# A change to a kernel

A Trainium2 kernel in Tile. Each change is traced through the code before it is run; then its result is given, and at the end why.

## The inputs

From the reference program:

~~~python
kernel_name = 'mk_seq_preln_d1_jaxref_r8_71c02e'
~~~

The reference program's inputs, by name, type and shape:

~~~text
L0_attn_x: float32 [2, 1024, 256]
L0_attn_q_kernel: float32 [256, 256]
L0_attn_k_kernel: float32 [256, 64]
L0_attn_v_kernel: float32 [256, 64]
L0_attn_out_kernel: float32 [256, 256]
L0_ffn_gate_w: float32 [60, 256]
L0_ffn_shared_gate_w: float32 [1, 256]
L0_ffn_w13: float32 [60, 352, 256]
L0_ffn_w2: float32 [60, 256, 176]
L0_ffn_se_gate_up_w: float32 [1408, 256]
L0_ffn_se_down_w: float32 [256, 704]
~~~

## The kernel

This version passes the check below. Parts that the changes do not touch are left out, as marked.

~~~python
from contextlib import ExitStack
import concourse.bass as bass
import concourse.tile as tile
from concourse import mybir
from concourse.masks import make_identity
from concourse._compat import with_exitstack
F32 = mybir.dt.float32
BF16 = mybir.dt.bfloat16
I32 = mybir.dt.int32
AF = mybir.ActivationFunctionType
ALU = mybir.AluOpType
AX = mybir.AxisListType
PSUM = bass.MemoryType.PSUM
P = 128
B, T, C = 2, 1024, 256
NT = B * T // P
TPB = T // P
NH, NKV, H = 16, 4, 16
G = NH // NKV
CC = C // P
QB = 512
NQ = T // QB
E, I = 60, 176
ISH = 704
NC2 = -(-ISH // P)
TOPK = 4
IB = I - P
W1C = 2 * P + 64 + IB
LN_EPS = 1e-5
RMS_EPS = 1e-6
FB = 512
RB = 4
CAPS = [208, 208, 208, 200, 192, 186, 182, 178, 176, 174, 172, 170, 168, 166, 164, 162, 160, 158]
CAPS += [156, 154, 154, 152, 150, 148, 146, 146, 144, 142, 142, 140, 140, 138, 138, 136, 136, 134]
CAPS += [128] * 24
CAP = max(CAPS)
SP = CAP // 2
ES = NT * P
OB = -(-(ES - min(CAPS)) // P)
SLT, TOK = C, C + TOPK
def first_of(cap):
    return -(-cap // 16) * 8
XA = 4
WA = 8
XR = C + 16
NEWTON = 3
PACE = mybir.DependencyInfo(mybir.DependencyClass.Sync, mybir.DependencyReason.SCHED_ONLY)
NONE = 1e6
# ... lines 49 to 65 left out
):
# ... lines 67 to 69 left out
    def pool(name, bufs, side="left", space=None):
        kw = {"side": side} if space is None else {"space": space}
        s = ExitStack()
        return s.enter_context(tc.tile_pool(name=name, bufs=bufs, reuse_waits="tile", **kw)), s
    const = ctx.enter_context(tc.tile_pool(name="const", bufs=1, side="left"))
    small = ctx.enter_context(tc.tile_pool(name="small", bufs=4, side="left"))
    wpool = ctx.enter_context(tc.tile_pool(name="wpool", bufs=WA, side="left"))
    acc = const.tile([P, NT, C], F32, name="acc")
    ident = const.tile([P, P], F32, name="ident")
    wgate_sb = const.tile([P, CC, E + 1], F32, name="wgate_sb")
    dram = ctx.enter_context(tc.tile_pool(name="dram", bufs=1, space=bass.MemoryType.DRAM))
    xg = dram.tile([E * ES + 2 * P, XR], F32, name="xg")
    yt = dram.tile([TOPK * NT * P, C], F32, name="yt")
    def row_stats(src, mv, i):
        st = small.tile([P, nc.vector.BN_STATS_DIM], F32, tag="st", name=f"st{i}")
        nc.vector.bn_stats(st, src)
        nc.vector.bn_aggr(mv, st)
    def rsqrt_of(dst, v):
        dims = list(v.shape)
        kind = "".join(str(n) for n in dims[1:])
        y = small.tile(dims, F32, tag=f"rs_y{kind}", name="rs_y")
        t = small.tile(dims, F32, tag=f"rs_t{kind}", name="rs_t")
# ... lines 92 to 100 left out
    share = const.tile([P, P], F32, name="share")
    nc.gpsimd.memset(share, 1.0 / C)
    tables = const.tile([P, 1], F32, name="tables")
    nc.scalar.activation(tables, share[:, 0:1], AF.Exp)
    make_identity(nc, ident)
    ends_of, ends_s = pool("ends", 1, "right")
    att, att_s = pool("att", 1, "right")
    pj, pj_s = pool("pj", 2, "right")
    xT_sb = pj.tile([P, CC, NT * P], F32, name="xT_sb", bufs=1)
    wqkv_sb = pj.tile([P, CC, NH * H + 2 * NKV * H], F32, name="wqkv_sb", bufs=1)
# ... lines 111 to 115 left out
    rope_sb = pj.tile([P, TPB, 2 * H], F32, name="rope_sb", bufs=1)
    nc.scalar.dma_start(rope_sb, rope)
    odd_sb = const.tile([P, 1], I32, name="odd_sb")
    nc.sync.dma_start(odd_sb, odd)
    wout_sb = ends_of.tile([P, G // 2, C], F32, name="wout_sb")
    nc.sync.dma_start(wout_sb, wout)
    nc.sync.dma_start(wgate_sb, wgate.rearrange("(c p) n -> p c n", p=P))
    tri_sb = const.tile([P, P + 2 * E], F32, name="tri_sb")
    nc.sync.dma_start(tri_sb, tri)
    room_sb = const.tile([E, 1], F32, name="room_sb")
# ... lines 126 to 131 left out
    kpad = [pj.tile([P, RB, H + NKV * 2 * H], F32, name=f"kpad{i}", bufs=1) for i in range(2)]
    vaug = att.tile([P, NT, NKV, 3 * H], F32, name="vaug")
# ... lines 134 to 136 left out
    void = pj.tile([SP, 2, XR], F32, name="void", bufs=1)
# ... lines 138 to 140 left out
        rows = xg[e * ES : e * ES + CAP, :].rearrange("(t p) c -> p t c", p=SP)
        nc.sync.dma_start(rows, void)
    zero = pj.tile([P, 2, C], F32, name="zero", bufs=1)
    nc.gpsimd.memset(zero, 0.0)
    for i in range(TOPK * NT // 2):
        rows = yt[2 * i * P : 2 * (i + 1) * P, :].rearrange("(t p) c -> p t c", p=P)
        nc.sync.dma_start(rows, zero)
    base = const.tile([P, E], F32, name="base")
    slotid = const.tile([P, E, 2], F32, name="slotid")
    keyrow = const.tile([P, E], F32, name="keyrow")
    keycol = const.tile([E, 1], F32, name="keycol")
    down = const.tile([E, E], F32, name="down")
    expno = const.tile([E, P], F32, name="expno")
    rankno = const.tile([E, 1], F32, name="rankno")
    slot1 = const.tile([P, 1], F32, name="slot1")
    rowno = const.tile([P, OB], F32, name="rowno")
    kplace = const.tile([P, TOPK], F32, name="kplace")
    tokno = const.tile([P, NT], F32, name="tokno")
# ... lines 159 to 177 left out
    tri_b = const.tile([P, P], BF16, name="tri_b")
    nc.gpsimd.tensor_copy(tri_b, tri_sb[:, 0:P])
    ones_b = const.tile([P, P], BF16, name="ones_b")
    nc.gpsimd.memset(ones_b, 1.0)
    ones_f = const.tile([E, P], F32, name="ones_f")
    nc.gpsimd.memset(ones_f, 1.0)
    pad = const.tile([P, RB, 8 - TOPK], F32, name="pad")
    for f in range(8 - TOPK):
        nc.gpsimd.memset(pad[:, :, f : f + 1], -1.0 - f)
    took = const.tile([P, NT, E], BF16, name="took")
    before = const.tile([P, NT + 1, E], BF16, name="before")
    nc.gpsimd.memset(before[:, 0, :], 0.0)
    mv2 = const.tile([P, NT, 2], F32, name="mv2")
    rstd2 = const.tile([P, NT], F32, name="rstd2")
    sg = const.tile([P, NT], F32, name="sg")
    wk = const.tile([P, NT, TOPK], F32, name="wk")
    cnt = const.tile([P, E], F32, name="cnt")
    nblk = const.tile([1, E + 1], I32, name="nblk")
    over = const.tile([P, E], F32, name="over")
    cap0 = const.tile([1, E], I32, name="cap0")
    start = const.tile([P, E], F32, name="start")
    byrank = const.tile([1, E], I32, name="byrank")
    mv = const.tile([P, NT, 2], F32, name="mv")
    ss = const.tile([P, 3, NT], F32, name="ss")
    rqk = const.tile([P, 3, NT], F32, name="rqk")
    qk0, qk0_s = pool("qk0", 1, "left")
    qT = [(qk0, att)[b].tile([P, G // 2, T], F32, name=f"qT{b}") for b in range(B)]
    kT = [(qk0, att)[b].tile([P, 2, T], F32, name=f"kT{b}") for b in range(B)]
# ... lines 206 to 208 left out
    def bank(n, name):
        return ps_misc.tile([P, n], F32, tag="misc", name=name)
    def any_bank(n, name):
        return ps_sc.tile([P, 2 * QB], F32, tag="sc", name=name)[:, 0:n]
    def warm(n):
        to = bank(P, "warm")
        for _ in range(n):
            nc.tensor.matmul(to, lhsT=ident, rhs=ident, start=True, stop=True)
    def center(a, b):
        mean = any_bank(b - a, f"wmean{a}")
        for c in range(CC):
            nc.tensor.matmul(
                mean, lhsT=share, rhs=wqkv_sb[:, c, a:b], start=c == 0, stop=c == CC - 1
            )
        nc.vector.tensor_tensor(
            wqkv_sb[:, :, a:b],
            wqkv_sb[:, :, a:b],
            mean[:, None, :].to_broadcast([P, CC, b - a]),
            ALU.subtract,
        )
    HH = H // 2
    TURNS = ((0, HH, H), (HH, 0, H + HH))
    def project_to(to, i, c0, n):
        for c in range(CC):
            nc.tensor.matmul(
                to,
                lhsT=xT_sb[:, c, i * P : (i + 1) * P],
                rhs=wqkv_sb[:, c, c0 : c0 + n],
                start=c == 0,
                stop=c == CC - 1,
            )
    def variance(tiles):
        for i in tiles:
            row_stats(acc[:, i, :], mv[:, i, :], i)
        of = slice(tiles[0], tiles[-1] + 1)
        nc.vector.tensor_scalar_add(ss[:, 2, of], mv[:, of, 1], LN_EPS)
    def norm(tiles, a, n):
        of = slice(tiles[0], tiles[-1] + 1)
        v = small.tile([P, 3, RB], F32, tag="ms", name=f"ms{tiles[0]}_{a}")[:, 0:n]
        for s in range(n):
            if a + s == 2:
                nc.vector.tensor_copy(v[:, s], ss[:, 2, of])
            else:
                nc.vector.scalar_tensor_tensor(
                    v[:, s],
                    ss[:, 2, of],
                    (RMS_EPS, H * RMS_EPS)[a + s],
                    ss[:, a + s, of],
                    ALU.mult,
                    ALU.add,
                )
        rsqrt_of(rqk[:, a : a + n, of], v)
    def rope_of(tiles):
        return rope_sb[:, tiles[0] % TPB : tiles[0] % TPB + len(tiles), :]
    def key_tiles(n):
        kv = pj.tile([P, RB, 2, NKV, H], F32, tag="kv", bufs=1, name=f"kv{n}")
        k1 = pj.tile([P, RB, NKV, H], F32, tag="k1", bufs=1, name=f"k1_{n}")
        k2 = pj.tile([P, RB, NKV, H], F32, tag="k2", bufs=1, name=f"k2_{n}")
        return kv, k1, k2
    def turn_keys(tiles, uk, k1, k2):
        pos = rope_of(tiles)
        nc.vector.tensor_tensor(
            k1, uk, pos[:, :, None, 0:H].to_broadcast([P, RB, NKV, H]), ALU.mult
        )
        for to, fr, s0 in TURNS:
            nc.vector.tensor_tensor(
                k2[:, :, :, to : to + HH],
                uk[:, :, :, fr : fr + HH],
                pos[:, :, None, s0 : s0 + HH].to_broadcast([P, RB, NKV, HH]),
                ALU.mult,
            )
        pad = kpad[tiles[0] // RB % 2][:, :, H:].rearrange("p t (g w) -> p t g w", g=NKV)
        nc.vector.tensor_add(pad[:, :, :, 0:H], k1, k2)
    def values(tiles, kv):
        for k, i in enumerate(tiles):
            nc.vector.tensor_scalar_mul(
                vaug[:, i].rearrange("p g (w h) -> p g w h", w=3)[:, :, 0:3:2, :],
                kv[:, k, 1][:, :, None, :].to_broadcast([P, NKV, 2, H]),
                rqk[:, 2, i : i + 1],
            )
    def keys(tiles, jj, bank, copy):
        tp = bank(RB * P, f"ktp{tiles[0]}_{jj}").rearrange("p (t n) -> p t n", t=RB)
        for k in range(RB):
            nc.tensor.transpose(
                tp[:, k, :], kpad[tiles[0] // RB % 2][:, k, H - H * jj :][:, 0:P], ident
            )
        c0 = tiles[0] % TPB * P
        copy(
            kT[tiles[0] // TPB][:, jj, c0 : c0 + RB * P], tp.rearrange("p t n -> p (t n)")
        )
    def queries(i, n, q, bank, copy):
        tp = bank(n * (G // 2) * P, f"qtp{i}").rearrange("p (j t n) -> p j t n", j=G // 2, t=n)
        for t in range(n):
            for jp in range(G // 2):
                nc.tensor.transpose(tp[:, jp, t, :], q[:, t, jp * P : (jp + 1) * P], ident)
        c0 = i % TPB * P
        copy(
            qT[i // TPB][:, :, c0 : c0 + n * P], tp.rearrange("p j t n -> p j (t n)")
        )
    def heads(u):
        return u.rearrange("p t (n h) -> p t n h", h=H)
    def project_first():
        tiles = range(RB)
        pos = rope_of(tiles)
        two = [P, 2, NH, H]
        pq = {}
        for k in range(0, RB, 2):
            pq[k] = any_bank(2 * NH * H, f"pq{k}").rearrange("p (t n) -> p t n", t=2)
            for t in range(2):
                project_to(pq[k][:, t], k + t, 0, NH * H)
        variance(tiles)
        t2 = pj.tile([P, RB, NH * H], F32, tag="t2", bufs=1, name="t2_0")
        for k in range(0, RB, 2):
            for t in range(2):
                sq = pj.tile([P, NH * H], F32, tag="sq", bufs=1, name=f"sq{k + t}")
                nc.scalar.activation(
                    sq,
                    pq[k][:, t],
                    AF.Square,
                    scale=(NH * H) ** -0.5,
                    accum_out=ss[:, 0, k + t : k + t + 1],
                )
            of_k = pos[:, k : k + 2]
            q1 = pj.tile([P, 2, NH * H], F32, tag="q1", name=f"q1_{k}")
            nc.vector.tensor_tensor(
                heads(q1), heads(pq[k]), of_k[:, :, None, 0:H].to_broadcast(two), ALU.mult
            )
            for to, fr, s0 in TURNS:
                nc.vector.tensor_tensor(
                    heads(t2[:, k : k + 2])[:, :, :, to : to + HH],
                    heads(pq[k])[:, :, :, fr : fr + HH],
                    of_k[:, :, None, s0 : s0 + HH].to_broadcast([P, 2, NH, HH]),
                    ALU.mult,
                )
            (nc.vector if k else nc.gpsimd).tensor_tensor(
                t2[:, k : k + 2], q1, t2[:, k : k + 2], ALU.add
            )
        pk = any_bank(RB * 2 * NKV * H, "pk0").rearrange("p (t n) -> p t n", t=RB)
        for k in tiles:
            project_to(pk[:, k], k, NH * H, 2 * NKV * H)
        kv, k1, k2 = key_tiles(0)
        nc.scalar.copy(kv.rearrange("p t w g h -> p t (w g h)"), pk)
        for k in tiles:
            sq = pj.tile([P, NKV * H], F32, tag="sqk1", bufs=1, name=f"sqk{k}")
            nc.scalar.activation(
                sq,
                kv[:, k, 0].rearrange("p g h -> p (g h)"),
                AF.Square,
                scale=NKV**-0.5,
                accum_out=ss[:, 1, k : k + 1],
            )
        warm(11)
        turn_keys(tiles, kv[:, :, 0], k1, k2)
        keys(tiles, 0, any_bank, nc.scalar.copy)
        keys(tiles, 1, any_bank, nc.scalar.copy)
        warm(7)
        norm(tiles, 0, 3)
        for k in tiles:
            r = rqk[:, 0, k : k + 1]
            if k < 2:
                nc.vector.tensor_scalar_mul(t2[:, k], t2[:, k], r)
            else:
                nc.scalar.activation(t2[:, k], t2[:, k], AF.Copy, scale=r)
        for k in tiles:
            queries(k, 1, t2[:, k : k + 1], any_bank, (nc.vector.tensor_copy, nc.scalar.copy)[k % 2])
        values(tiles, kv)
    def project(tiles):
        copy = nc.vector.tensor_copy
        set_ = tiles[0] // RB
        of = slice(tiles[0], tiles[-1] + 1)
        b = tiles[0] // TPB
        if b == 1:
            for k in range(0, RB, 2):
                variance(tiles[k : k + 2])
                yield
        pk = bank(RB * 2 * NKV * H, f"pk{set_}").rearrange("p (t n) -> p t n", t=RB)
        for k, i in enumerate(tiles):
            project_to(pk[:, k], i, NH * H, 2 * NKV * H)
        kv, k1, k2 = key_tiles(set_)
        copy(kv.rearrange("p t w g h -> p t (w g h)"), pk)
        uk = kv[:, :, 0]
        of_k = uk.rearrange("p t g h -> p t (g h)")
        def square_keys():
            sq = pj.tile([P, RB, NKV * H], F32, tag="sqk", bufs=1, name=f"sqk{set_}")
            nc.vector.scalar_tensor_tensor(sq, of_k, 1.0 / NKV, of_k, ALU.mult, ALU.mult)
            nc.vector.tensor_reduce(ss[:, 1, of], sq, AX.X, ALU.add)
        if b == 0:
            turn_keys(tiles, uk, k1, k2)
            square_keys()
            variance(tiles)
        else:
# ... lines 400 to 402 left out
            yield
            values(tiles, kv)
            nc.vector.tensor_tensor(
                of_k, of_k, rqk[:, 1, of, None].to_broadcast([P, RB, NKV * H]), ALU.mult
            )
            yield
            turn_keys(tiles, uk, k1, k2)
        yield
        for jj in range(2):
            keys(tiles, jj, bank, copy)
            if b == 0 and jj == 0:
                norm(tiles, 1, 2)
                values(tiles, kv)
            yield
        u = pj.tile([P, RB, NH * H], F32, tag="u", bufs=1, name=f"u{set_}")
        t2 = pj.tile([P, RB, NH * H], F32, tag="t2", bufs=1, name=f"t2_{set_}")
        pos = rope_of(tiles)
        for k in range(0, RB, 2):
            pq = bank(2 * NH * H, f"pq{tiles[k]}").rearrange("p (t n) -> p t n", t=2)
            for t in range(2):
                project_to(pq[:, t], tiles[k + t], 0, NH * H)
            copy(u[:, k : k + 2], pq)
            for t in (k, k + 1):
                sq = pj.tile([P, NH * H], F32, tag="sq", bufs=1, name=f"sq{tiles[t]}")
                nc.vector.scalar_tensor_tensor(
                    sq,
                    u[:, t],
                    1.0 / (NH * H),
                    u[:, t],
                    ALU.mult,
                    ALU.mult,
                    accum_out=ss[:, 0, tiles[t] : tiles[t] + 1],
                )
            for to, fr, s0 in TURNS:
                for t in (k, k + 1):
                    nc.gpsimd.tensor_tensor(
                        heads(t2[:, t : t + 1])[:, 0, :, to : to + HH],
                        heads(u[:, t : t + 1])[:, 0, :, fr : fr + HH],
                        pos[:, t, None, s0 : s0 + HH].to_broadcast([P, NH, HH]),
                        ALU.mult,
                    )
# ... lines 444 to 446 left out
        for k in range(0, RB, 2):
            for t in (k, k + 1):
                i = tiles[t]
                rq = rqk[:, 0, i : i + 1]
                q1 = pj.tile([P, 2, NH * H], F32, tag="q1", name=f"q1_{i}")[:, 0]
                q1 = q1.rearrange("p (n h) -> p n h", h=H)
                nc.vector.scalar_tensor_tensor(
                    q1,
                    heads(u[:, t : t + 1])[:, 0],
                    rq,
                    pos[:, t, None, 0:H].to_broadcast([P, NH, H]),
                    ALU.mult,
                    ALU.mult,
# ... lines 460 to 464 left out
            yield
            queries(tiles[k], 2, t2[:, k : k + 2], bank, copy)
            yield
    def scores(b, qb, jp, jj, s):
        t0, s0 = qb * QB, s * P
        scs = []
        for half in range(2):
            sc = ps_sc.tile([P, 2, QB], F32, tag="sc", name="sc")
            scs.append(sc)
            for gg in range(2):
                r = 32 * (2 * half + gg)
                nc.tensor.matmul(
                    sc[:, gg, :],
                    lhsT=kT[b][r : r + 32, jj, s0 : s0 + P],
                    rhs=qT[b][r : r + 32, jp, t0 : t0 + QB],
                    start=True,
                    stop=True,
                )
        es = []
        exps.clear()
        i = b * TPB + s
        for sc in scs:
            ex = att.tile([P, 2, QB], F32, tag="ex", bufs=4, name="ex")
            exps.append(
                nc.scalar.activation(ex, sc, AF.Exp, scale=rqk[:, 1, i : i + 1] if b == 0 else 1.0)
            )
            es.append(ex)
        return es
    SWAP = [(m + H) % 32 for m in range(32)]
    slow = []
    later = []
    exps = []
    weighs = []
    num = den = None
    def group_end(av, encT, jp, jj):
        nonlocal num, den
        if jj == 0:
            num = ends_of.tile([P, QB], F32, tag="num", bufs=2, name="num")
            den = ends_of.tile([P, QB], F32, tag="den", bufs=2, name="den")
            nc.vector.tensor_copy(num, av)
            slow.append(lambda d=den, n=num: nc.vector.stream_shuffle(d, n, SWAP))
            return
        while slow:
            slow.pop(0)()
        n, d = num, den
        den2 = ends_of.tile([P, QB], F32, tag="den2", bufs=1, name="den2")
        nc.vector.copy_predicated(n, odd_sb.to_broadcast([P, QB]), av)
        nc.vector.stream_shuffle(den2, av, SWAP)
        slow.append(lambda: nc.vector.copy_predicated(d, odd_sb.to_broadcast([P, QB]), den2))
        for c in range(0, QB, P):
            slow.append(lambda c=c: nc.vector.reciprocal(d[:, c : c + P], d[:, c : c + P]))
            if c // P % 2:
                h = slice(c - P, c + P)
                slow.append(lambda h=h: nc.vector.tensor_mul(encT[:, jp, h], n[:, h], d[:, h]))
    def out_step(i, t, encT):
        def step():
            po = bank(2 * C, f"po{i}").rearrange("p (t c) -> p t c", t=2)
            for k in range(2):
                for jp in range(G // 2):
                    nc.tensor.matmul(
                        po[:, k, :],
                        lhsT=encT[:, jp, (t + k) * P : (t + k + 1) * P],
                        rhs=wout_sb[:, jp, :],
                        start=jp == 0,
                        stop=jp == G // 2 - 1,
                    )
            nc.vector.tensor_add(acc[:, i : i + 2, :], po, acc[:, i : i + 2, :])
        return step
    scatters = []
    def route(n, tiles, gap, copy):
        nt = len(tiles)
        of_n = slice(tiles[0], tiles[-1] + 1)
        def rtile(tag, width, bufs=2):
            return rw.tile([P, RB, width], F32, tag=tag, bufs=bufs, name=f"{tag}{n}")[:, 0:nt, :]
        for k, i in enumerate(tiles):
            row_stats(acc[:, i, :], mv2[:, i, :], i)
            if k % 2:
                yield
        v = small.tile([P, nt], F32, tag="var2", name=f"var2_{n}")
# ... lines 544 to 546 left out
        for i in tiles:
# ... lines 548 to 554 left out
            )
        nc.gpsimd.tensor_copy(xs[:, of_n, TOK], tokno[:, of_n])
        yield
        if nt < RB:
            yield
        lg = rtile("lg", E + 1)
        for k in range(0, nt, 2):
            tp = bank(2 * CC * P, f"tp2_{tiles[k]}").rearrange("p (c t n) -> p c t n", c=CC, t=2)
            for t in range(2):
                for c in range(CC):
# ... lines 565 to 583 left out
        nmx = small.tile([P, RB], F32, tag="nmx", name=f"nmx{n}")[:, 0:nt]
# ... lines 585 to 594 left out
        sm = small.tile([P, RB], F32, tag="sm", name=f"sm{n}")[:, 0:nt]
# ... lines 596 to 640 left out
        def send(t, k, behind_of):
            i = tiles[t]
            at_ = const.tile([P, 1], I32, name=f"idx{i}_{k}")
            a = nc.vector.scalar_tensor_tensor(
                at_, a4[:, t, k : k + 1], -1.0, none[:, t, k : k + 1], ALU.add, ALU.add
            )
            if behind_of is not None:
                tc.add_manual_dep(a.ins, behind_of.ins.name, PACE, reason="scatters by turns")
            s = nc.gpsimd.indirect_dma_start(
                out=xg[:, :],
                out_offset=bass.IndirectOffsetOnAxis(ap=at_, axis=0),
                in_=xs[:, i, :],
                in_offset=None,
                bounds_check=E * ES - 1,
                oob_is_err=False,
            )
            if scatters:
                tc.declare_no_dep(s.ins, group="scatter", reason="rows of their own")
            tc.add_to_no_dep_group("scatter", s.ins)
            scatters.append(s)
# ... lines 661 to 663 left out
        def weigh(t, i):
            hit = rw.tile([P, E], F32, tag="hit", name=f"hit{n}")
            for k in range(TOPK):
                nc.vector.scalar_tensor_tensor(
                    hit,
                    slot[:, t, :],
                    at[:, t, k : k + 1],
                    cw[:, t, :],
                    ALU.is_equal,
                    ALU.mult,
                    accum_out=wk[:, i, k : k + 1],
                )
# ... lines 676 to 678 left out
    def count(bank):
# ... lines 680 to 695 left out
        ahead_of = rk.tile([E, E], F32, name="ahead_of")
        nc.vector.tensor_scalar(ahead_of, keyrow[0:E, :], keycol, 1.0, ALU.is_lt, ALU.mult)
        behind_it = rk.tile([E, 1], F32, name="behind_it")
        nc.vector.tensor_reduce(behind_it, ahead_of, AX.X, ALU.add)
        has = rk.tile([E, E], F32, name="has")
        nc.vector.tensor_scalar(has, down, behind_it, 1.0, ALU.is_equal, ALU.mult)
        key["ahead_of"], key["has"] = ahead_of, has
    def ranks(bank):
# ... lines 704 to 709 left out
        rank = rk.tile([P, E], F32, name="rank")
# ... lines 711 to 714 left out
        has_room = rk.tile([E, E], F32, name="has_room")
# ... lines 716 to 720 left out
        caps = rk.tile([P, E], F32, name="caps")
# ... lines 722 to 726 left out
        more = rk.tile([1, E, OB], F32, name="more_b")
# ... lines 728 to 733 left out
        blks = rk.tile([1, E + 1], F32, name="blks")
# ... lines 735 to 738 left out
    def shared(blocks, sw, ps_sg, ps_so):
        def ups(n, hs):
            for m in range(NC2):
                last = m == NC2 - 1
                ps = []
                for part in range(1 if last else 2):
                    p = ps_sg.tile([P, FB], F32, tag=f"sg{part}", name=f"sg{n}_{m}_{part}")
# ... lines 746 to 763 left out
        def downs(n, hs):
            for t in range(FB // P):
                i = n * (FB // P) + t
                po = ps_so.tile([P, C], F32, tag="so", name=f"so{i}")
# ... lines 768 to 781 left out
        ahead = None
        for n in blocks:
            hs = sw.tile([P, NC2, FB], F32, tag="hs", name=f"hs{n}")
# ... lines 785 to 790 left out
    def up(xT, w, h, n, ps_gu, name):
        ab = ps_gu.tile([P, 2, P * 2], F32, tag="gua", name=f"gua{name}")
        ps = {"ga": ab[:, 0, :], "ua": ab[:, 1, :]}
        ps["gub"] = ps_gu.tile([P, P * 2], F32, tag="gub", name=f"gub{name}")
        for part, c0, m in (("ga", 0, P), ("ua", P, P), ("gub", 2 * P, 64 + IB)):
            for c in range(CC):
                nc.tensor.matmul(
                    ps[part][0:m, 0:n],
                    lhsT=w[:, c * W1C + c0 : c * W1C + c0 + m],
                    rhs=xT[:, c, 0:n],
                    start=c == 0,
                    stop=c == CC - 1,
                )
        nc.scalar.activation(h[:, 0, 0:n], ps["ga"][:, 0:n], AF.Silu)
        nc.vector.tensor_mul(h[:, 0, 0:n], h[:, 0, 0:n], ps["ua"][:, 0:n])
        nc.scalar.activation(h[0:IB, 1, 0:n], ps["gub"][64 : 64 + IB, 0:n], AF.Silu)
        nc.vector.tensor_mul(h[0:IB, 1, 0:n], h[0:IB, 1, 0:n], ps["gub"][0:IB, 0:n])
    scattered = []
    def send_back(y, at):
        s = nc.gpsimd.indirect_dma_start(
            out=yt[:, :],
            out_offset=bass.IndirectOffsetOnAxis(ap=at, axis=0),
            in_=y,
            in_offset=None,
            bounds_check=TOPK * NT * P - 1,
            oob_is_err=False,
        )
        if scattered:
            tc.declare_no_dep(s.ins, group="back", reason="rows of their own")
        tc.add_to_no_dep_group("back", s.ins)
        scattered.append(s)
    def place(dst, rows, me, behind=0.0):
        n = rows.shape[0]
        k0 = small.tile([n, 1], F32, tag="k0", name="k0")
        hit = small.tile([n, TOPK], F32, tag="wh", name="wh")
        nc.vector.scalar_tensor_tensor(
            hit, rows[:, SLT : SLT + TOPK], me, kplace[0:n, :], ALU.is_equal, ALU.mult,
            accum_out=k0,
        )
        nc.vector.scalar_tensor_tensor(
            dst, k0, behind, rows[:, TOK : TOK + 1], ALU.add, ALU.add
        )
    n2 = sum(cap > P for cap in CAPS)
    by_4 = [r for k in range(4) for r in range(k, n2, 4)]
    turn_of = [
        r for _, r in sorted(
            [((k + 0.5) / n2, r) for k, r in enumerate(by_4)]
            + [((k + 0.5) / (E - n2), n2 + k) for k in range(E - n2)]
        )
# ... lines 840 to 842 left out
    def expert_at(r):
        if r not in nos:
            nos[r] = nc.values_load(
                byrank[0:1, r : r + 1],
                engines=(mybir.EngineType.SP,),
                min_val=0,
                max_val=E - 1,
            )
        return nos[r]
    def bring(k):
        no = expert_at(turn_of[k])
        w = wpool.tile([P, CC * W1C + 2 * C], F32, tag="w", name=f"w{k}")
        nc.sync.dma_start(w, wexp[bass.ds(no, 1)].rearrange("o p c -> p (o c)"))
        ws.append(w)
    order = [
        (b, qb, jp, jj, s)
# ... lines 859 to 861 left out
        for jj in range(2)
        for s in range(TPB)
    ]
    with tc.manual_schedule(engines={mybir.EngineType.PE}), ExitStack() as both:
        both.enter_context(
            tc.manual_schedule(
                engines={mybir.EngineType.Activation, mybir.EngineType.DVE, mybir.EngineType.Pool}
            )
        )
        warm(5)
        center(0, NH * H)
        center(NH * H, 3 * P)
        project_first()
        late = project(range(RB, TPB))
        R = len(order)
        RQ = R // (B * NQ)
        behind = [(0, late)]
        for k in (2, 3):
            behind.append((0, project(range(k * RB, (k + 1) * RB))))
        ends = []
        def fill(r):
            if ends and ends[0][0] <= r:
                ends.pop(0)[1]()
                return
            while behind and behind[0][0] <= r:
                try:
                    next(behind[0][1])
                    return
                except StopIteration:
                    behind.pop(0)
        encT = av = None
        ahead = scores(*order[0])
        for r, (b, qb, jp, jj, s) in enumerate(order):
            if r == R // B:
# ... lines 896 to 899 left out
                qk0_s.close()
                fc, fc_s = pool("fc", 1, "left")
                xs = fc.tile([P, NT, XR], F32, name="xs")
                nc.gpsimd.memset(xs[:, :, C:XR], 0.0)
                x2T = fc.tile([P, CC, NT * P], F32, name="x2T")
                ws1_sb = fc.tile([P, CC, 2 * ISH], F32, name="ws1_sb")
                nc.sync.dma_start(ws1_sb, ws1.rearrange("(c p) n -> p c n", p=P))
                ws2_sb = fc.tile([P, NC2, C], F32, name="ws2_sb")
                nc.sync.dma_start(ws2_sb, ws2.rearrange("(c p) n -> p c n", p=P))
                rw, rw_s = pool("rw", 2, "left")
                for n in range(B * NQ - 1):
                    tiles = range(n * RB, (n + 1) * RB)
                    behind.append(
                        ((n + 1) * RQ + 8, route(n, tiles, 3, nc.vector.tensor_copy))
                    )
            es = ahead
            if r + 1 < R:
                ahead = scores(*order[r + 1])
            if r != 1 and s < TPB - 1:
                fill(r)
            if jp == 0 and jj == 0 and s == 0:
                encT = ends_of.tile(
                    [P, G // 2, QB], F32, tag="encT", bufs=1, name=f"encT{b}_{qb}"
                )
            if s == 0:
                av = ps_av.tile([P, QB], F32, tag="av", name=f"av{b}_{qb}_{jp}_{jj}")
# ... lines 926 to 953 left out
        def bank(n, name):
            turns[0] += 1
            of = (ps_misc, ps_m2)[turns[0] % 2]
            return of.tile([P, n], F32, tag="misc", name=name)
# ... lines 958 to 961 left out
        rest = [
            route(NT // RB - 1 + k, range(NT - RB + k * h, NT - RB + (k + 1) * h), 1, nc.scalar.copy)
            for k in range(2)
        ]
# ... lines 966 to 969 left out
        def order_experts():
            count(bank)
            yield
            steps = ranks(bank)
            next(steps)
            for k in range(WA):
                bring(k)
            yield
            yield from steps
# ... lines 979 to 983 left out
        half = len(blocks) // 2
        for r, _ in enumerate(shared(blocks[:half], sw, ps_sg, ps_so)):
            if ends:
                fill(R + r)
            for k, steps in enumerate(rest):
                if r >= 3 + 3 * k and next(steps, R) == R:
                    went[k] = True
            if all(went):
                next(ranked, None)
            for _ in range(1 if r < 2 * (2 * NC2 - 1) else 2):
                if later or weighs and r >= 12:
                    (later or weighs).pop(0)()
        assert not ends and all(went) and next(ranked, R) == R
        for piece in later + weighs:
            piece()
        sp_s.close()
        both.close()
        rk_s.close()
        for s in (ps_so_s, ps_sg_s, ps_m2_s, ps_misc_s, sw_s, rw_s, ends_s):
            s.close()
        eh, eh_s = pool("eh", 1, "right")
        hbuf = [eh.tile([P, 2, CAP], F32, name=f"hbuf{i}") for i in range(3)]
        for h in hbuf:
            nc.gpsimd.memset(h, 0.0)
        ew, ew_s = pool("ework", 4, "right")
        ps_x, ps_x_s = pool("ps_x", 2, space=PSUM)
        ps_gu, ps_gu_s = pool("ps_gu", 2, space=PSUM)
        ps_y, ps_y_s = pool("ps_y", 2, space=PSUM)
        def tile_of(cap):
            return (first_of(cap), 2) if cap > P else (cap, 1)
        def rows_of(r):
            rows, n = tile_of(CAPS[r])
            no = expert_at(r)
            xe = ew.tile([P, 2, XR], F32, tag="xe", bufs=XA + 3, name=f"xe{r}")[0:rows, 0:n, :]
            nc.sync.dma_start(
                xe, xg[bass.ds(no * ES, n * rows), :].rearrange("(t p) c -> p t c", p=rows)
            )
            return xe
        def turned(r, xe):
            rows, n = tile_of(CAPS[r])
            tp = ps_x.tile([P, CC, CAP], F32, tag="tpe", name=f"tpe{r}")[:, :, 0 : CAPS[r]]
            for t in range(n):
                m = min(rows, CAPS[r] - t * rows)
                for c in range(CC):
                    nc.tensor.transpose(
                        tp[:, c, t * rows : t * rows + m],
                        xe[0:m, t, c * P : (c + 1) * P],
                        ident[0:m, 0:m],
                    )
            xT = ew.tile([P, CC, CAP], F32, tag="xT", name=f"xT{r}")[:, :, 0 : CAPS[r]]
            nc.vector.tensor_copy(xT, tp)
            return xT
        def second(r, w, h, xe):
            rows, n = tile_of(CAPS[r])
            dst = ew.tile([P, 2], I32, tag="dst", name=f"dst{r}")[0:rows, :]
            for t in range(n):
                behind = tri_sb[0:rows, P + E + r : P + E + r + 1] if t else 0.0
                place(dst[:, t : t + 1], xe[:, t, :], slotid[0:rows, r, t : t + 1], behind)
            po = ps_y.tile([P, 2, C], F32, tag="ye", name=f"ye{r}")[0:rows, 0:n, :]
            ys = ew.tile([P, 2, C], F32, tag="ys", name=f"ys{r}")[0:rows, 0:n, :]
            for t in range(n):
                for k in range(2):
                    nc.tensor.matmul(
                        po[:, t, :],
                        lhsT=h[:, k, t * rows : (t + 1) * rows],
                        rhs=w[:, CC * W1C + k * C : CC * W1C + (k + 1) * C],
                        start=k == 0,
                        stop=k == 1,
                    )
            nc.scalar.copy(ys, po)
            for t in range(n):
                send_back(ys[:, t, :], dst[:, t : t + 1])
        with tc.manual_schedule(
            engines={mybir.EngineType.Activation, mybir.EngineType.DVE, mybir.EngineType.SP}
        ):
            xes = {}
            xTs = {}
            for k in range(XA):
                xes[k] = rows_of(turn_of[k])
            with tc.issue_after(added[-1].ins):
                xTs[0] = turned(turn_of[0], xes[0])
            xTs[1] = turned(turn_of[1], xes[1])
            ahead = None
            for k, r in enumerate(turn_of):
                h = hbuf[k % 3]
                up(xTs.pop(k), ws[k], h, CAPS[r], ps_gu, f"{r}")
                last = (r, ws[k], h, xes.pop(k))
                if k + 2 < E:
                    xTs[k + 2] = turned(turn_of[k + 2], xes[k + 2])
                if ahead is not None:
                    second(*ahead)
                ahead = last
                if k + XA < E:
                    xes[k + XA] = rows_of(turn_of[k + XA])
                if 1 <= k and WA + k - 1 < E:
                    bring(WA + k - 1)
            second(*ahead)
    def over_block(e, j, c0, w):
        r0 = nc.snap(e * ES + c0 + j * P)
        xo = ew.tile([P, XR], F32, tag="xo", bufs=1, name="xo")
        nc.sync.dma_start(xo, xg[bass.ds(r0, P), :])
        ok = small.tile([P, 1], I32, tag="ok", name="ok")
        nc.vector.tensor_tensor(ok, rowno[:, bass.ds(j, 1)], over[:, bass.ds(e, 1)], ALU.is_lt)
        xz = ew.tile([P, XR], F32, tag="xz", bufs=1, name="xz")
        nc.gpsimd.memset(xz, 0.0)
        nc.gpsimd.memset(xz[:, TOK : TOK + 1], NONE)
        nc.vector.copy_predicated(xz, ok.to_broadcast([P, XR]), xo)
        me = small.tile([P, 1], F32, tag="me", name="me")
        nc.vector.tensor_add(me, rowno[:, bass.ds(j, 1)], start[:, bass.ds(e, 1)])
        dst = ew.tile([P, 1], I32, tag="dst", name="dst_o")
        place(dst, xz, me)
        tp = ps_x.tile([P, CC, P], F32, tag="tpe", name="tpe_o")
        for c in range(CC):
            nc.tensor.transpose(tp[:, c, :], xz[:, c * P : (c + 1) * P], ident)
        xT = ew.tile([P, CC, P], F32, tag="xT", name="xT_o")
        nc.scalar.copy(xT, tp)
        h = hbuf[0]
        up(xT, w, h, P, ps_gu, "_o")
        po = ps_y.tile([P, C], F32, tag="ye", name="ye_o")
        for k in range(2):
            nc.tensor.matmul(
                po,
                lhsT=h[:, k, 0:P],
                rhs=w[:, CC * W1C + k * C : CC * W1C + (k + 1) * C],
                start=k == 0,
                stop=k == 1,
            )
        ys = ew.tile([P, C], F32, tag="ys", name="ys_o")
        nc.vector.tensor_copy(ys, po)
        send_back(ys, dst)
    most = nc.values_load(nblk[0:1, E : E + 1], min_val=0, max_val=OB)
    with tc.If(most > 0):
        with tc.For_i(0, E) as e:
            n_e = nc.values_load(nblk[0:1, bass.ds(e, 1)], min_val=0, max_val=OB)
            with tc.If(n_e > 0):
                w = wpool.tile([P, CC * W1C + 2 * C], F32, tag="w", name="w_o")
                nc.sync.dma_start(w, wexp[bass.ds(e, 1)].rearrange("o p c -> p (o c)"))
                c0 = nc.values_load(
                    cap0[0:1, bass.ds(e, 1)], min_val=min(CAPS), max_val=CAP
                )
                with tc.For_i(0, n_e) as j:
# ... lines 1125 to 1131 left out
    def gather(i):
        got = gw.tile([P, TOPK, C], F32, tag="got", name=f"got{i}")
        rows = yt.rearrange("(k n p) c -> n p k c", k=TOPK, p=P)
        nc.sync.dma_start(got, rows[i])
        for k in range(TOPK):
            nc.vector.scalar_tensor_tensor(
                acc[:, i, :], got[:, k, :], wk[:, i, k : k + 1], acc[:, i, :], ALU.mult, ALU.add
            )
# ... lines 1140 to 1153 left out
def _laid_out(inputs):
# ... lines 1155 to 1183 left out
    half = np.tile([first_of(cap) if cap > P else 0 for cap in CAPS], (P, 1)).astype(np.float32)
# ... lines 1185 to 1199 left out
def kernel(**inputs):
# ... lines 1201 to 1205 left out
    for name, a in _laid_out(inputs).items():
        a = np.ascontiguousarray(a)
        arrays[f"in_{name}_dram"] = a
        args.append(
            nc.dram_tensor(
# ... lines 1211 to 1213 left out
    args.append(nc.dram_tensor("out_0_dram", (B, T, C), F32, kind="ExternalOutput").ap())
# ... lines 1215 to 1219 left out
~~~

## The check

Each version is built for the chip and then run in the instruction-level simulator with its race detector on. The run must end, and the outputs must be finite and agree with the reference within bounds. A version can fail by a data race, a semaphore race, a deadlock, NaN or inf, wrong values, a read of memory that it has not written, or a refusal by the build. The simulator fills memory that was never written with NaN and refuses most reads of bytes that still belong to an earlier tile. Tile gives a tile its slot at its first write; tiles of one tag take their slots in the order in which the code first writes them, while other ready work may be reordered; a deadlock over slots is found when the kernel is built.

## Change 1, to the kernel above

~~~diff
--- before.py
+++ after.py
@@ -34,6 +34,7 @@
 CAPS += [156, 154, 154, 152, 150, 148, 146, 146, 144, 142, 142, 140, 140, 138, 138, 136, 136, 134]
 CAPS += [128] * 24
 CAP = max(CAPS)
+BY_COLUMNS = 176
 SP = CAP // 2
 ES = NT * P
 OB = -(-(ES - min(CAPS)) // P)
@@ -261,10 +262,9 @@
     def rope_of(tiles):
         return rope_sb[:, tiles[0] % TPB : tiles[0] % TPB + len(tiles), :]
     def key_tiles(n):
-        kv = pj.tile([P, RB, 2, NKV, H], F32, tag="kv", bufs=1, name=f"kv{n}")
         k1 = pj.tile([P, RB, NKV, H], F32, tag="k1", bufs=1, name=f"k1_{n}")
         k2 = pj.tile([P, RB, NKV, H], F32, tag="k2", bufs=1, name=f"k2_{n}")
-        return kv, k1, k2
+        return k1, k2
     def turn_keys(tiles, uk, k1, k2):
         pos = rope_of(tiles)
         nc.vector.tensor_tensor(
@@ -346,7 +346,8 @@
         pk = any_bank(RB * 2 * NKV * H, "pk0").rearrange("p (t n) -> p t n", t=RB)
         for k in tiles:
             project_to(pk[:, k], k, NH * H, 2 * NKV * H)
-        kv, k1, k2 = key_tiles(0)
+        kv = pj.tile([P, RB, 2, NKV, H], F32, tag="kv", name="kv0")
+        k1, k2 = key_tiles(0)
         nc.scalar.copy(kv.rearrange("p t w g h -> p t (w g h)"), pk)
         for k in tiles:
             sq = pj.tile([P, NKV * H], F32, tag="sqk1", bufs=1, name=f"sqk{k}")
@@ -357,11 +358,23 @@
                 scale=NKV**-0.5,
                 accum_out=ss[:, 1, k : k + 1],
             )
-        warm(11)
-        turn_keys(tiles, kv[:, :, 0], k1, k2)
-        keys(tiles, 0, any_bank, nc.scalar.copy)
-        keys(tiles, 1, any_bank, nc.scalar.copy)
-        warm(7)
+        ahead = range(RB, TPB)
+        pk = bank(RB * 2 * NKV * H, "pk1").rearrange("p (t n) -> p t n", t=RB)
+        for k, i in enumerate(ahead):
+            project_to(pk[:, k], i, NH * H, 2 * NKV * H)
+        kv_a = pj.tile([P, RB, 2, NKV, H], F32, tag="kv", name="kv1")
+        nc.scalar.copy(kv_a.rearrange("p t w g h -> p t (w g h)"), pk)
+        u_a = pj.tile([P, RB, NH * H], F32, tag="u", bufs=1, name="u1")
+        pq_a = {}
+        for k, to in ((0, any_bank), (2, bank)):
+            pq_a[k] = to(2 * NH * H, f"pq{RB + k}").rearrange("p (t n) -> p t n", t=2)
+            for t in range(2):
+                project_to(pq_a[k][:, t], ahead[k + t], 0, NH * H)
+            if k == 0:
+                nc.scalar.copy(u_a[:, 0:2], pq_a[0])
+                turn_keys(tiles, kv[:, :, 0], k1, k2)
+                keys(tiles, 0, any_bank, nc.scalar.copy)
+                keys(tiles, 1, any_bank, nc.scalar.copy)
         norm(tiles, 0, 3)
         for k in tiles:
             r = rqk[:, 0, k : k + 1]
@@ -371,8 +384,10 @@
                 nc.scalar.activation(t2[:, k], t2[:, k], AF.Copy, scale=r)
         for k in tiles:
             queries(k, 1, t2[:, k : k + 1], any_bank, (nc.vector.tensor_copy, nc.scalar.copy)[k % 2])
+        nc.scalar.copy(u_a[:, 2:4], pq_a[2])
         values(tiles, kv)
-    def project(tiles):
+        return kv_a, u_a
+    def project(tiles, kv=None, u=None):
         copy = nc.vector.tensor_copy
         set_ = tiles[0] // RB
         of = slice(tiles[0], tiles[-1] + 1)
@@ -381,11 +396,13 @@
             for k in range(0, RB, 2):
                 variance(tiles[k : k + 2])
                 yield
-        pk = bank(RB * 2 * NKV * H, f"pk{set_}").rearrange("p (t n) -> p t n", t=RB)
-        for k, i in enumerate(tiles):
-            project_to(pk[:, k], i, NH * H, 2 * NKV * H)
-        kv, k1, k2 = key_tiles(set_)
-        copy(kv.rearrange("p t w g h -> p t (w g h)"), pk)
+        if kv is None:
+            pk = bank(RB * 2 * NKV * H, f"pk{set_}").rearrange("p (t n) -> p t n", t=RB)
+            for k, i in enumerate(tiles):
+                project_to(pk[:, k], i, NH * H, 2 * NKV * H)
+            kv = pj.tile([P, RB, 2, NKV, H], F32, tag="kv", name=f"kv{set_}")
+            copy(kv.rearrange("p t w g h -> p t (w g h)"), pk)
+        k1, k2 = key_tiles(set_)
         uk = kv[:, :, 0]
         of_k = uk.rearrange("p t g h -> p t (g h)")
         def square_keys():
@@ -414,14 +431,17 @@
                 norm(tiles, 1, 2)
                 values(tiles, kv)
             yield
-        u = pj.tile([P, RB, NH * H], F32, tag="u", bufs=1, name=f"u{set_}")
+        made = u is not None
+        if not made:
+            u = pj.tile([P, RB, NH * H], F32, tag="u", bufs=1, name=f"u{set_}")
         t2 = pj.tile([P, RB, NH * H], F32, tag="t2", bufs=1, name=f"t2_{set_}")
         pos = rope_of(tiles)
         for k in range(0, RB, 2):
-            pq = bank(2 * NH * H, f"pq{tiles[k]}").rearrange("p (t n) -> p t n", t=2)
-            for t in range(2):
-                project_to(pq[:, t], tiles[k + t], 0, NH * H)
-            copy(u[:, k : k + 2], pq)
+            if not made:
+                pq = bank(2 * NH * H, f"pq{tiles[k]}").rearrange("p (t n) -> p t n", t=2)
+                for t in range(2):
+                    project_to(pq[:, t], tiles[k + t], 0, NH * H)
+                copy(u[:, k : k + 2], pq)
             for t in (k, k + 1):
                 sq = pj.tile([P, NH * H], F32, tag="sq", bufs=1, name=f"sq{tiles[t]}")
                 nc.vector.scalar_tensor_tensor(
@@ -507,9 +527,13 @@
         while slow:
             slow.pop(0)()
         n, d = num, den
+        both = ends_of.tile([P, QB], F32, tag="both", bufs=1, name="both")
         den2 = ends_of.tile([P, QB], F32, tag="den2", bufs=1, name="den2")
-        nc.vector.copy_predicated(n, odd_sb.to_broadcast([P, QB]), av)
-        nc.vector.stream_shuffle(den2, av, SWAP)
+        nc.vector.tensor_copy(both, av)
+        def take():
+            nc.vector.copy_predicated(n, odd_sb.to_broadcast([P, QB]), both)
+            nc.vector.stream_shuffle(den2, both, SWAP)
+        slow.append(take)
         slow.append(lambda: nc.vector.copy_predicated(d, odd_sb.to_broadcast([P, QB]), den2))
         for c in range(0, QB, P):
             slow.append(lambda c=c: nc.vector.reciprocal(d[:, c : c + P], d[:, c : c + P]))
@@ -871,8 +895,7 @@
         warm(5)
         center(0, NH * H)
         center(NH * H, 3 * P)
-        project_first()
-        late = project(range(RB, TPB))
+        late = project(range(RB, TPB), *project_first())
         R = len(order)
         RQ = R // (B * NQ)
         behind = [(0, late)]
@@ -1039,20 +1062,48 @@
             for t in range(n):
                 behind = tri_sb[0:rows, P + E + r : P + E + r + 1] if t else 0.0
                 place(dst[:, t : t + 1], xe[:, t, :], slotid[0:rows, r, t : t + 1], behind)
-            po = ps_y.tile([P, 2, C], F32, tag="ye", name=f"ye{r}")[0:rows, 0:n, :]
-            ys = ew.tile([P, 2, C], F32, tag="ys", name=f"ys{r}")[0:rows, 0:n, :]
-            for t in range(n):
+            po = ps_y.tile([P, 2, C], F32, tag="ye", name=f"ye{r}")
+            down = w[:, CC * W1C :].rearrange("p (k c) -> p k c", k=2)
+            def send(po):
+                ys = ew.tile([P, 2, C], F32, tag="ys", name=f"ys{r}")[0:rows, 0:n, :]
+                nc.scalar.copy(ys, po[0:rows, 0:n, :])
+                for t in range(n):
+                    send_back(ys[:, t, :], dst[:, t : t + 1])
+            if not P < CAPS[r] <= BY_COLUMNS:
+                for t in range(n):
+                    for k in range(2):
+                        nc.tensor.matmul(
+                            po[0:rows, t, :],
+                            lhsT=h[:, k, t * rows : (t + 1) * rows],
+                            rhs=down[:, k, :],
+                            start=k == 0,
+                            stop=k == 1,
+                        )
+                send(po)
+                return None
+            for c in range(CC):
                 for k in range(2):
                     nc.tensor.matmul(
-                        po[:, t, :],
-                        lhsT=h[:, k, t * rows : (t + 1) * rows],
-                        rhs=w[:, CC * W1C + k * C : CC * W1C + (k + 1) * C],
+                        po[:, c, 0 : CAPS[r]],
+                        lhsT=down[:, k, c * P : (c + 1) * P],
+                        rhs=h[:, k, 0 : CAPS[r]],
                         start=k == 0,
                         stop=k == 1,
                     )
-            nc.scalar.copy(ys, po)
-            for t in range(n):
-                send_back(ys[:, t, :], dst[:, t : t + 1])
+            yT = ew.tile([P, CC, CAP], F32, tag="yT", bufs=2, name=f"yT{r}")[:, :, 0 : CAPS[r]]
+            nc.scalar.copy(yT, po[:, :, 0 : CAPS[r]])
+            def turn():
+                tp = ps_y.tile([P, 2, C], F32, tag="ye", name=f"yr{r}")
+                for t in range(n):
+                    m = min(rows, CAPS[r] - t * rows)
+                    for c in range(CC):
+                        nc.tensor.transpose(
+                            tp[0:m, t, c * P : (c + 1) * P],
+                            yT[:, c, t * rows : t * rows + m],
+                            ident,
+                        )
+                send(tp)
+            return turn
         with tc.manual_schedule(
             engines={mybir.EngineType.Activation, mybir.EngineType.DVE, mybir.EngineType.SP}
         ):
@@ -1063,21 +1114,26 @@
             with tc.issue_after(added[-1].ins):
                 xTs[0] = turned(turn_of[0], xes[0])
             xTs[1] = turned(turn_of[1], xes[1])
-            ahead = None
+            ahead = left = None
             for k, r in enumerate(turn_of):
                 h = hbuf[k % 3]
                 up(xTs.pop(k), ws[k], h, CAPS[r], ps_gu, f"{r}")
                 last = (r, ws[k], h, xes.pop(k))
                 if k + 2 < E:
                     xTs[k + 2] = turned(turn_of[k + 2], xes[k + 2])
+                turn, left = left, None
                 if ahead is not None:
-                    second(*ahead)
+                    left = second(*ahead)
+                if turn is not None:
+                    turn()
                 ahead = last
                 if k + XA < E:
                     xes[k + XA] = rows_of(turn_of[k + XA])
                 if 1 <= k and WA + k - 1 < E:
                     bring(WA + k - 1)
-            second(*ahead)
+            for turn in (left, second(*ahead)):
+                if turn is not None:
+                    turn()
     def over_block(e, j, c0, w):
         r0 = nc.snap(e * ES + c0 + j * P)
         xo = ew.tile([P, XR], F32, tag="xo", bufs=1, name="xo")
~~~

### Trace

1. The hunks in order.
- `BY_COLUMNS = 176`: a new constant.
- `key_tiles` drops kv; `kv0` moves into `project_first` under tag "kv" with the pool's default bufs, 2 in pj.
- `project_first`: both `warm` calls go. `pk1`, `kv1`, `u1`, `pq4` (tag "sc") and `pq6` (tag "misc") are added, with a late copy of `pq_a[2]`; it returns `kv_a, u_a`.
- `project` takes kv and u and skips the projections if they are given.
- `group_end`: new SBUF tile `both`; the predicated copy and the shuffle are deferred into `slow`.
- `late` is built from `project_first()`.
- `second`: caps above 128 and up to 176 use transposed down matmuls into "ye", a copy to new tag "yT" (bufs 2), and a deferred `turn` into another "ye" tile.
- The expert loop carries `left`.

2. Slots of the kv and u tags. "kv" is written in the order kv0, kv1, then kv2 by a later `project`. Two slots hold kv0 and kv1; kv2 waits for the readers of kv0, the last of which is `values(tiles, kv)` in `project_first`, and that is issued before any generator runs. "u" has one slot: u1 is filled by two ACT copies, and u2 follows the reads of u1 in `late`, which stands first in `behind`. The growth is 4·2·4·16·4 = 2048 bytes per partition for kv. No cycle.

3. Could PSUM slots lock in `project_first`? PE order is pq0, pq2, pk0, pk1, pq4, two keys groups, pq6, then the queries. "misc" is used by `warm` (no reader), the `center` means are on "sc", then pk1, then pq6. pq6 needs pk1 released, and `nc.scalar.copy(kv_a...)` comes on ACT before `nc.scalar.copy(u_a[:, 0:2], pq_a[0])`. Nothing between pq6 and its late copy asks for "misc": `keys` and `queries` there use `any_bank`. The "sc" tiles pq0 and pq2 are released by the ACT Squares, which precede these ACT copies, and by DVE reads that precede `turn_keys` in DVE order. Even with one misc bank the chain moves forward.

4. Does `project` read u1 before it is complete? u1's second half is written by the last ACT copy in `project_first`, traced before `late` is stepped. The squares use `u[:, t]` for t 0..3, all written. `ss[:, 1, of]` for tiles 4..7 still comes from `square_keys`. Closed.

5. `group_end`. `both` is a local name, so the outer ExitStack `both` is untouched. `tensor_copy(both, av)` reads PSUM and writes SBUF, legal on DVE. `take` captures n and den2; num and den have bufs 2, so the next jj == 0 group takes the other slot. `while slow` drains before the next `both` write. The queue is now 8 entries long instead of 7: does an `out_step` come before the last `tensor_mul(encT...)`? The popping of `slow` and the delays put into `ends` lie in left-out lines, so this stays undecided.

6. The column branch's matmuls. `po[:, c, 0 : CAPS[r]]` has 128 output partitions, and two column blocks of 256 floats fill one bank. Each c group is closed by k = 1 before the next c starts, so the second `start` clearing bits over the bank (the Trainium skill's PSUM page gives the zero region as the whole bank × quadrants) does no harm to a finished sum. `down` is a view of w at CC·W1C, 512 columns, matching the old slices. h rows 48..127 for k = 1 are zero from the hbuf memset. `yT` copies exactly the written columns 0..cap.

7. Slots in the loop. yT has 2 bufs: at trip k `second` writes one while `left` holds the previous; the older one has been turned. "ye" has 2 bufs: `po` of `second` comes first, then `yr` of the older turn; the copy of `po` is on ACT before the copy of `yr`. "dst" has 4 bufs and is held one trip longer. No cycle. At the end, `second(*ahead)` is evaluated before `left` is called, the same order as within the loop.

8. What does `turn` write, and what does `send(tp)` read? Write: `m = min(rows, CAPS[r] - t * rows)`, then `tp[0:m, t, c * P : (c + 1) * P]`. Read: `nc.scalar.copy(ys, po[0:rows, 0:n, :])`.
- cap 176 (r = 8): first_of = 11·8 = 88; t = 0 gives m = 88, t = 1 gives m = 88. Full.
- cap 168 (r = 12): first_of = ceil(168/16)·8 = 88; t = 0 m = 88; t = 1 m = min(88, 80) = 80. Partitions 80..87 of tp[:, 1, :] get no write, yet `send` reads 0..87 for both t.
- cap 160: rows = 80, m = 80 twice, full.
- cap 174 (r = 9): m = 86, partitions 86 and 87 missing.
- cap 134: rows = 72, m = 62, ten partitions missing.

9. Does anything else write those partitions? `tp` is a fresh tile of tag "ye" named `yr{r}`; its only writers are these transposes. The old branch used `lhsT=h[:, k, t * rows : (t + 1) * rows]`, all rows columns, with the zeroed hbuf beyond the cap, so every row read was written; that branch is kept only outside 129..176. Transposes write only m output partitions: the skill's PSUM page says data on inactive partitions of a quadrant is untouched. The slot earlier held another "ye" tile, e.g. the `po` of an expert with 104 rows or a full 128-partition column result, so the bytes belong to an earlier tile.

10. Would the dropped rows excuse it? Their destinations may lie out of bounds of yt through `behind`, so the values may never land; but the ACT copy reads the bytes before that, and the check refuses such a read. `by_4` starts 0, 4, 8, 12, so r = 12 comes early in the expert loop, always, whatever the routing.

11. Weighing. The earlier phases show no printed fault; the `slow` length against `ends` is hidden. The copy in `send` from `yr12`, partitions 80..87 of half 1, is certain on every schedule: it reads PSUM bytes which this tile never wrote. The forecast is a refused read of another tile's data in the expert phase.

Verdict before the run: it reads memory that it has not written, or goes out of bounds (chance of passing: 8 in 100).

### Result

The version read memory that it had not written, or went out of bounds.

~~~text
RuntimeError: Attempt to read data for psum tensor yr12_4419 (id: 399) accessed memory that's potentially conflicting with
  - yr8_4360 (line 1096, id: 394)
~~~

## Trying a fix

Step 8 found it: `yr12_4419` (id 399) is the refused tile, its partitions 80..87 of half 1 unwritten. The slot's earlier tile is `yr8_4360` (id 394, with line 1096), written 88 rows deep in both halves, instead of the `po` tiles step 9 suggested. Transposes must supply every row that `send` reads.

~~~diff
--- before.py
+++ after.py
@@ -1082,23 +1082,23 @@
                 send(po)
                 return None
+            wide = n * rows
             for c in range(CC):
                 for k in range(2):
                     nc.tensor.matmul(
-                        po[:, c, 0 : CAPS[r]],
+                        po[:, c, 0:wide],
                         lhsT=down[:, k, c * P : (c + 1) * P],
-                        rhs=h[:, k, 0 : CAPS[r]],
+                        rhs=h[:, k, 0:wide],
                         start=k == 0,
                         stop=k == 1,
                     )
-            yT = ew.tile([P, CC, CAP], F32, tag="yT", bufs=2, name=f"yT{r}")[:, :, 0 : CAPS[r]]
-            nc.scalar.copy(yT, po[:, :, 0 : CAPS[r]])
+            yT = ew.tile([P, CC, CAP], F32, tag="yT", bufs=2, name=f"yT{r}")[:, :, 0:wide]
+            nc.scalar.copy(yT, po[:, :, 0:wide])
             def turn():
                 tp = ps_y.tile([P, 2, C], F32, tag="ye", name=f"yr{r}")
                 for t in range(n):
-                    m = min(rows, CAPS[r] - t * rows)
                     for c in range(CC):
                         nc.tensor.transpose(
-                            tp[0:m, t, c * P : (c + 1) * P],
-                            yT[:, c, t * rows : t * rows + m],
+                            tp[0:rows, t, c * P : (c + 1) * P],
+                            yT[:, c, t * rows : (t + 1) * rows],
                             ident,
                         )
~~~

Both halves now get `rows` partitions, exactly what `send` copies. `wide` is at most 176, within `CAP` 208 and the 256 columns of a `po` block. Columns of `h` beyond the cap hold memset zeros or finite values of an earlier expert, as in the row branch, and their destinations are computed as before. No tile is added. The remaining risk is a wrong value hidden by this refusal, chiefly the longer `slow` queue against `ends` in left-out lines. Chance of passing: 82 in 100.

The patched version passed the check.

The pass confirms that `yr12` is now written wherever `send` reads it, and shows no second fault on the inputs used; the patched version was not run on a chip. The patch cures the fault and keeps the column branch and the deferred `turn`. It gives up only the trimming to the cap: padding columns are computed, copied and transposed too. Trimming `send` would be another place, but both its copy and the rows of `ys` and `dst` that `send_back` reads would have to stop at `m` rows per half.

## Why change 1 failed

The deciding rule is the check's: most reads of bytes still belonging to an earlier tile are refused, the ACT copy in `send` among them. The passing kernel's matmuls took `t * rows : (t + 1) * rows` of `h` and so wrote every row that the copy reads.

For a chip, likely only the checker objects (not run). The passing kernel also fills these rows with foreign numbers: `hbuf[2]` columns 168..175 still hold rank 4's values. So they must be dropped or overwritten later; the `behind` values that would show it are left out.

The trace in hindsight. Steps 8 to 10 decided it. Step 9 is false in "with the zeroed hbuf beyond the cap": rank 12 is trip 5, on `hbuf[2]`, where rank 4 (trip 2, cap 192) wrote columns 168..175; they are written, but no longer hold the memset's zeros. The false phrase does not alter the finding. The order of `slow` against `ends` in step 5 rested on left-out lines; the patched version keeps that code and passes, which settles the doubt for the simulator only. Whether the extra rows are dropped (step 10) stays unprinted.

To carry over. When a full-height matmul is replaced by transposes trimmed to the valid count, compare the partitions written with those the later copy reads, for a cap that does not fill both halves, as 168 does not fill two halves of 88 rows.
